# A change to a kernel

A Trainium2 kernel in raw Bass. Each change is traced through the code before it is run; then its result is given, and at the end why.

## The inputs

From the reference program:

~~~python
kernel_name = 'mk_gnn_ffn_d4_gnn_r16_d9afd5'
~~~

The reference program's inputs, by name, type and shape:

~~~text
x: float32 [625, 512]
src: int32 [20000]
dst: int32 [20000]
edge_type_32: int32 [20000]
edge_weight: float32 [20000]
edge_weight1: float32 [20000, 1]
L0_gnn_weight: float32 [8, 512, 512]
L0_gnn_bias: float32 [512]
L0_ffn_Wg: float32 [512, 16]
L0_ffn_bg: float32 [16]
L0_ffn_We: float32 [16, 512, 512]
L0_ffn_be: float32 [16, 512]
L1_gnn_W_conv: float32 [512, 128]
L1_gnn_b_conv: float32 [128]
L1_gnn_W_lin: float32 [128, 512]
L1_gnn_b_lin: float32 [512]
L1_ffn_gate_weight: float32 [1, 512, 8]
L1_ffn_experts: float32 [8, 512, 512]
L2_gnn_bases: float32 [8, 512, 512]
L2_gnn_w_comp: float32 [32, 8]
L2_gnn_h_bias: float32 [512]
L2_ffn_W_ih: float32 [4, 2048, 512]
L2_ffn_W_hh: float32 [4, 2048, 512]
L2_ffn_b_ih: float32 [4, 2048]
L2_ffn_b_hh: float32 [4, 2048]
L2_ffn_W_sel: float32 [4, 1536]
L2_ffn_b_sel: float32 [4]
L3_gnn_W1: float32 [512, 1024]
L3_gnn_att_src1: float32 [4, 256]
L3_gnn_att_dst1: float32 [4, 256]
L3_gnn_b1: float32 [1024]
L3_gnn_W2: float32 [1024, 1024]
L3_gnn_att_src2: float32 [4, 256]
L3_gnn_att_dst2: float32 [4, 256]
L3_gnn_b2: float32 [1024]
L3_gnn_fcW: float32 [1024, 512]
L3_gnn_fcb: float32 [512]
L3_ffn_r_w1: float32 [512, 128]
L3_ffn_r_b1: float32 [128]
L3_ffn_r_w2: float32 [128, 3]
L3_ffn_r_b2: float32 [3]
L3_ffn_wq0: float32 [512, 512]
L3_ffn_wk0: float32 [512, 512]
L3_ffn_wv0: float32 [512, 512]
L3_ffn_wo0: float32 [512, 512]
L3_ffn_wq1: float32 [512, 512]
L3_ffn_wk1: float32 [512, 256]
L3_ffn_wv1: float32 [512, 256]
L3_ffn_wo1: float32 [512, 512]
L3_ffn_wq2: float32 [512, 512]
L3_ffn_wk2: float32 [512, 64]
L3_ffn_wv2: float32 [512, 64]
L3_ffn_wo2: float32 [512, 512]
~~~

## The kernel

This version passes the check below. Parts that the changes do not touch are left out, as marked.

~~~python
from contextlib import ExitStack
import concourse.bass as bass
from concourse import mybir
from concourse.alu_op_type import AluOpType as ALU
F32 = mybir.dt.float32
F16 = mybir.dt.float16
BF16 = mybir.dt.bfloat16
U32 = mybir.dt.uint32
I32 = mybir.dt.int32
ACT = mybir.ActivationFunctionType
X_AXIS = mybir.AxisListType.X
RMAX = bass.bass_isa.ReduceOp.absmax
N = 625
D = 512
R = 125
NT = N // R
KC = D // 128
# ... lines 18 to 25 left out
    B = Buffers()
    B.I = I
    def sb(name, shape, dt):
        return ctx.enter_context(nc.sbuf_tensor(name, shape, dt))
    def sem(name):
        return ctx.enter_context(nc.semaphore(name))
    B.x = sb("x", [R, NT, D], F32)
    B.xn_full = sb("xn", [128, NT * D], F32)
    B.xn = B.xn_full[0:R, :].rearrange("p (j d) -> p j d", j=NT)
    B.xnT = sb("xnT", [128, KC * N], F32)
    B.ident = sb("ident", [128, 128], F32)
    B.iota_h = sb("iota_h", [R, N], F16)
    B.iota_f = sb("iota_f", [R, N], F32)
    B.ones = sb("ones", [128, 128], F32)
    B.zero = sb("zero", [128, 512], BF16)
    B.srci = sb("srci", [R, ET], I32)
    B.w = sb("w", [R, ET], F32)
    B.srcf = sb("srcf", [R, ET], F32)
    B.dstf = sb("dstf", [R, ET], F32)
    B.cnt = sb("cnt", [R, NT, N], F32)
    B.wdeg = sb("wdeg", [R, NT], F32)
    B.stats = sb("ln_stats_sb", [R, NT, 6], F32)
    B.mv = sb("ln_mv", [R, NT, 2], F32)
    B.var = sb("ln_var_sb", [R, NT], F32)
    B.root = sb("ln_root", [R, NT], F32)
    B.rstd = sb("ln_rstd_sb", [R, NT], F32)
    B.bank = [ctx.enter_context(nc.psum_tensor(f"bank{i}", [128, 512], F32)) for i in range(8)]
    B.ln_stats, B.ln_aggr, B.ln_rstd, B.ln_norm, B.ln_turn, B.ln_xnT, B.ln_var, B.ln_sqrt = [
        sem(n) for n in ("ln_stats", "ln_aggr", "ln_rstd", "ln_norm", "ln_turn", "ln_xnT", "ln_var", "ln_sqrt")]
    B.ln_calls = 0
    return B
def load_constants(nc, B):
    I = B.I
    with ExitStack() as ctx:
        loaded = ctx.enter_context(nc.semaphore("const_loaded"))
        block = ctx.enter_context(nc.Block())
        @block.sync
        def _(sp):
            sp.dma_start(B.x[:], I["x"].rearrange("(j p) d -> p j d", p=R)).then_inc(loaded, 16)
            sp.dma_start(B.ident[:], I["c_ident"]).then_inc(loaded, 16)
            sp.wait_ge(loaded, 32)
        @block.vector
        def _(dve):
            nc.vector.memset(B.ones[:], 1.0)
            nc.vector.memset(B.zero[:], 0.0)
        @block.gpsimd
        def _(pool):
            nc.gpsimd.iota(B.iota_f[:], [[1, N]], base=0, channel_multiplier=0,
                           allow_small_or_imprecise_dtypes=True)
            nc.gpsimd.iota(B.iota_h[:], [[1, N]], base=0, channel_multiplier=0,
                           allow_small_or_imprecise_dtypes=True)
# ... lines 77 to 107 left out
        def _(pe):
            for j in range(NT):
                pe.wait_ge(B.ln_norm, base + j + 1)
                for c in range(KC):
                    t = nc.tensor.transpose(B.bank[j][:, c * R:(c + 1) * R],
                                            B.xn[:, j, c * 128:(c + 1) * 128], B.ident[0:R, 0:R])
                t.then_inc(B.ln_turn, 1)
        @block.scalar
        def _(act):
            act.wait_ge(B.ln_var, call + 1)
            nc.scalar.activation(B.root[:], B.var[:], ACT.Sqrt).then_inc(B.ln_sqrt, 1)
            for j in range(NT):
                act.wait_ge(B.ln_turn, base + j + 1)
                nc.scalar.copy(B.xnT[:].rearrange("p (c n) -> p c n", c=KC)[:, :, j * R:(j + 1) * R],
                               B.bank[j][:, 0:KC * R].rearrange("p (c n) -> p c n", c=KC)).then_inc(B.ln_xnT, 1)
def count_edges(nc, ctx, B):
    I = B.I
    def sb(name, shape, dt):
        return here.enter_context(nc.sbuf_tensor(name, shape, dt))
    def sem(name):
        return nc.alloc_semaphore(name)
    (loaded, cast, wsplit, hot_ready, hot_used, wcols, done) = [
        sem("cnt_" + n) for n in "loaded cast wsplit hot_ready hot_used wcols done".split()]
    evac = sem("cnt_evac")
    S = N + 3
# ... lines 133 to 139 left out
        block = here.enter_context(nc.Block())
# ... lines 141 to 143 left out
        def _(sp):
            for dst, name in ((B.srci, "src"), (dsti, "dst"), (B.w, "edge_weight")):
                sp.dma_start(dst[:], I[name].rearrange("(p k) -> p k", p=R)).then_inc(loaded, 16)
# ... lines 147 to 195 left out
def chebyshev(nc, ctx, B):
    I = B.I
    K = I["L0_gnn_weight"].shape[0]
    def sb(name, shape, dt):
        return here.enter_context(nc.sbuf_tensor(name, shape, dt))
    def sem(name):
        return nc.alloc_semaphore(name)
# ... lines 203 to 206 left out
    w_loaded = (w_loaded0, w_loaded1)
    xnT = B.xnT[:].rearrange("p (c n) -> p c n", c=KC)
    with ExitStack() as here:
        wk = sb("cheb_w", [128, 2, KC, D], F32)
        bias = sb("cheb_bias", [1, D], F32)
# ... lines 212 to 219 left out
        block = here.enter_context(nc.Block())
        @block.sync
        def _(sp):
            sp.dma_start(bias[:], I["L0_gnn_bias"].rearrange("(a d) -> a d", a=1)).then_inc(bias_loaded, 16)
            for i, k in enumerate(reversed(range(K))):
                if i >= 2:
                    sp.wait_ge(w_used, i - 1)
                sp.dma_start(wk[:, i % 2], I["L0_gnn_weight"][k].rearrange("(c p) n -> p c n", p=128)
                             ).then_inc(w_loaded[i % 2], 16)
# ... lines 229 to 276 left out
        def _(act):
            act.wait_ge(dinv_step, 3)
            nc.scalar.activation(root[:], deg[:], ACT.Sqrt).then_inc(root_done, 1)
# ... lines 280 to 322 left out
def route_expert(nc, ctx, B):
    I = B.I
    EX = I["L0_ffn_Wg"].shape[1]
    def sb(name, shape, dt):
        return here.enter_context(nc.sbuf_tensor(name, shape, dt))
    def sem(name):
        return nc.alloc_semaphore(name)
# ... lines 330 to 333 left out
    xnT = B.xnT[:].rearrange("p (c n) -> p c n", c=KC)
    with ExitStack() as here:
# ... lines 336 to 344 left out
        score = sb("route_score", [1, EX], F32)
        total_e = sb("route_total_e", [1, 1], F32)
        inv = sb("route_inv", [1, 1], F32)
        best = sb("route_best", [1, 8], F32)
        pick = sb("route_pick", [1, 8], U32)
        gate = sb("route_gate", [1, 1], F32)
        gates = sb("route_gates", [R, 1], F32)
        block = here.enter_context(nc.Block())
# ... lines 353 to 386 left out
        def _(act):
            act.wait_ge(top_step, 4)
            nc.scalar.activation(score[:], logit[:], ACT.Exp, bias=neg_top[:], accum_out=total_e[:]
                                 ).then_inc(exp_done, 1)
# ... lines 391 to 413 left out
def gcn(nc, ctx, B):
    I = B.I
    H = I["L1_gnn_W_conv"].shape[1]
    def sb(name, shape, dt):
        return here.enter_context(nc.sbuf_tensor(name, shape, dt))
    def sem(name):
        return nc.alloc_semaphore(name)
    (loaded, deg_step, root_done, rsqrt_step, h_done, h_scaled, h_stored, idx_kept, hot_ready,
     hot_used, agg_done, agg_kept, bias_ready, bias_done, out_done) = [sem("gcn_" + n) for n in (
         "loaded deg_step root_done rsqrt_step h_done h_scaled h_stored idx_kept hot_ready "
         "hot_used agg_done agg_kept bias_ready bias_done out_done").split()]
# ... lines 425 to 427 left out
    xnT = B.xnT[:].rearrange("p (c n) -> p c n", c=KC)
    with ExitStack() as here:
# ... lines 430 to 442 left out
        hot = sb("gcn_hot", [R, 2, N], F32)
        aggT = sb("gcn_aggT", [H, N], F32)
        block = here.enter_context(nc.Block())
        @block.sync
        def _(sp):
            sp.dma_start(wc[:], I["L1_gnn_W_conv"].rearrange("(c p) h -> p c h", p=128)).then_inc(loaded, 16)
            sp.dma_start(wl[:], I["L1_gnn_W_lin"]).then_inc(loaded, 16)
            sp.dma_start(bc[:], I["L1_gnn_b_conv"].rearrange("(h a) -> h a", a=1)).then_inc(loaded, 16)
            sp.dma_start(bl[:], I["L1_gnn_b_lin"].rearrange("(a d) -> a d", a=1)).then_inc(loaded, 16)
            sp.wait_ge(h_scaled, NT)
            sp.dma_start(h_dram.rearrange("(j p) h -> p j h", p=R), h[:]).then_inc(h_stored, 16)
# ... lines 454 to 466 left out
        def _(dve):
# ... lines 468 to 481 left out
            def hots(k, b):
# ... lines 483 to 511 left out
        def _(act):
            act.wait_ge(deg_step, 3)
            nc.scalar.activation(root[:], deg[:], ACT.Sqrt).then_inc(root_done, 1)
# ... lines 515 to 549 left out
def choose_experts(nc, ctx, B):
    I = B.I
# ... lines 552 to 554 left out
    def sb(name, shape, dt):
        return here.enter_context(nc.sbuf_tensor(name, shape, dt))
    def sem(name):
        return nc.alloc_semaphore(name)
    (g_loaded, w_loaded0, w_loaded1, logit_done, step, sum_done, gates_ready, gatesT_done, pick_step, taken_ready,
     taken_done, prod_done, added) = [sem("choose_" + n) for n in (
         "g_loaded w_loaded0 w_loaded1 logit_done step sum_done gates_ready gatesT_done pick_step taken_ready "
         "taken_done prod_done added").split()]
    w_loaded = (w_loaded0, w_loaded1)
    xnT = B.xnT[:].rearrange("p (c n) -> p c n", c=KC)
# ... lines 565 to 579 left out
        block = here.enter_context(nc.Block())
# ... lines 581 to 686 left out
def relational(nc, ctx, B):
    with nc.sbuf_tensor("rel_largest", [128, L2_BASES + 2], F32) as largest:
        B.largest = largest
# ... lines 690 to 695 left out
def relational_rows(nc, ctx, B):
    I = B.I
    NB = I["L2_gnn_bases"].shape[0]
# ... lines 699 to 704 left out
    def sb(name, shape, dt):
        return here.enter_context(nc.sbuf_tensor(name, shape, dt))
    def sem(name):
        return nc.alloc_semaphore(name)
    (comp_loaded, mix_ready, filled, kept_v, kept_a, last_stored, base_looked) = [sem("rel_" + n) for n in (
        "comp_loaded mix_ready filled kept_v kept_a last_stored base_looked").split()]
    w_loaded = [sem(f"rel_w_loaded{b}") for b in range(NB)]
# ... lines 712 to 715 left out
    B.rel_h = nc.dram_tensor("rel_h", (N * NR, D), F32, kind="Internal").ap()
    xnT = B.xnT[:].rearrange("p (c n) -> p c n", c=KC)
# ... lines 718 to 734 left out
        block = here.enter_context(nc.Block())
# ... lines 736 to 887 left out
BUFS = 4
def relational_sum(nc, ctx, B):
    I = B.I
    NR = I["c_w_compT"].shape[1]
    NB = L2_BASES
    def sb(name, shape, dt):
        return here.enter_context(nc.sbuf_tensor(name, shape, dt))
    def sem(name):
        return nc.alloc_semaphore(name)
# ... lines 897 to 902 left out
    with ExitStack() as here:
        et = sb("sum_et", [R, ET], I32)
        norm = sb("sum_norm", [R, ET], F32)
        bias = sb("sum_bias", [1, D], F32)
# ... lines 907 to 911 left out
        hot = sb("sum_hot", [R, BUFS, N], F16)
        mx = sb("sum_mx", [128, 3], F32)
        mxa = sb("sum_mxa", [128, 3], F32)
        bound = sb("sum_bound", [128, 1], F32)
        expo = sb("sum_expo", [128, 1], I32)
        code = sb("sum_code", [128, 2], I32)
        bits = sb("sum_bits", [128, 2], I32)
        scale, inv = bits[0:R, 0:1].bitcast(F32), bits[0:R, 1:2].bitcast(F32)
        block = here.enter_context(nc.Block())
        @block.sync
        def _(sp):
            sp.dma_start(et[:], I["edge_type_32"].rearrange("(p k) -> p k", p=R)).then_inc(loaded, 16)
            sp.dma_start(norm[:], I["edge_weight1"].rearrange("(p k) a -> p (k a)", p=R)).then_inc(loaded, 16)
            sp.dma_start(bias[:], I["L2_gnn_h_bias"].rearrange("(a d) -> a d", a=1)).then_inc(loaded, 16)
# ... lines 926 to 1000 left out
        def _(act):
            act.wait_ge(norm_ready, 1)
            with act.Fori(0, ET // SLOTS) as g:
                for i in range(SLOTS):
# ... lines 1005 to 1010 left out
                    nc.scalar.activation(parts[:, i % BUFS, 0, :], rows[:, i, :], ACT.Copy,
                                         scale=norm[:, bass.ds(k, 1)]).then_inc(hi_ready, 1)
# ... lines 1013 to 1033 left out
CELLS = 4
# ... lines 1035 to 1042 left out
PIECES = 16
# ... lines 1044 to 1049 left out
def lstm(nc, ctx, B):
    with ExitStack() as here:
        def sb(name, shape, dt):
            return here.enter_context(nc.sbuf_tensor("lstm_" + name, shape, dt))
        L = Buffers()
        L.raw = sb("w", [128, BLOCKS + SHIFT, 512], F32)
        L.inv = sb("inv_scale", [128, 1], F32)
# ... lines 1057 to 1063 left out
def lstm_inputs(nc, ctx, B, L):
    I = B.I
    def sb(name, shape, dt):
        return here.enter_context(nc.sbuf_tensor("xg_" + name, shape, dt))
    def sem(name):
        return nc.alloc_semaphore("xg_" + name)
    (b_loaded, w_bias, bias_step, bias_stored, counts_kept, done, hi_ready, rest_ready, mid_ready, lo_ready, lx_done,
     lx_kept, lx_stored, max_step, max_all, scale_step, scale_ready, high_ready, low_ready) = [sem(n) for n in (
         "b_loaded w_bias bias_step bias_stored counts_kept done hi_ready rest_ready mid_ready lo_ready lx_done "
         "lx_kept lx_stored max_step max_all scale_step scale_ready high_ready low_ready").split()]
    w_loaded = [sem(f"w_loaded{i}") for i in range(2)]
    piece_loaded = [sem(f"piece_loaded{i}") for i in range(PIECES)]
    stored = [sem(f"stored{i}") for i in range(4)]
    GROUPS = GATES * 4
    TILES = GROUPS * NT
    PER = BLOCKS // PIECES
    B.xg = nc.dram_tensor("lstm_xg", (GROUPS, STEPS, 3, 512), BF16, kind="Internal").ap()
    B.bias = nc.dram_tensor("lstm_bias", (GROUPS, 3, 512), BF16, kind="Internal").ap()
    B.lx = nc.dram_tensor("lstm_lx", (STEPS, CELLS), F32, kind="Internal").ap()
    B.cnt_kept = nc.dram_tensor("lstm_cnt", (R, NT, N), F32, kind="Internal").ap()
    xnT = B.xnT[:].rearrange("p (c n) -> p c n", c=KC)
# ... lines 1085 to 1090 left out
    split = L.raw[:].bitcast(F16).rearrange("p n (a k) -> p n a k", a=2)
    with ExitStack() as here:
        w = sb("w", [128, 2, KC, 512], F32)
        ws = sb("ws", [128, KC, CELLS], F32)
        bs = sb("bs", [1, CELLS], F32)
        lx = sb("lx_sb", [R, NT, CELLS], F32)
        mx = sb("mx", [128, PIECES], F32)
        mx1 = sb("mx1", [128, 1], F32)
        mxa = sb("mxa", [128, 1], F32)
        expo = sb("expo", [128, 1], I32)
        code = sb("code", [128, 2], I32)
        bits = sb("bits", [128, 2], I32)
        scale = bits[:, 0:1].bitcast(F32)
        block = here.enter_context(nc.Block())
# ... lines 1105 to 1252 left out
def lstm_steps(nc, ctx, B, L):
    I = B.I
    def sb(name, shape, dt):
        return here.enter_context(nc.sbuf_tensor("step_" + name, shape, dt))
    def sem(name):
        return nc.alloc_semaphore("step_" + name)
# ... lines 1259 to 1270 left out
    score = B.bank[4][0:1, 0:8]
    halves = [(c, a) for c in range(KC) for a in range(2)]
    with ExitStack() as here:
# ... lines 1274 to 1280 left out
        pick = sb("pick", [1, 8], U32)
# ... lines 1282 to 1287 left out
        block = here.enter_context(nc.Block())
# ... lines 1289 to 1291 left out
        def _(sp):
            def load(k, slot):
                for a in range(3):
                    sp.dma_start(xg[16 * a:16 * a + 16, bass.ds(slot * XG_CHUNK, XG_CHUNK), :],
                                 B.xg[:, bass.ds(k * XG_CHUNK, XG_CHUNK), a, :]).then_inc(xg_loaded, 16)
# ... lines 1297 to 1312 left out
        def _(pool):
            def keep(t, n):
                pool.wait_ge(h_ready, n)
                nc.gpsimd.tensor_copy(L.h[:, bass.ds(t * 4, 4)], state[:, 4:8]).then_inc(h_kept, 1)
            keep(0, 1)
            with pool.Fori(1, STEPS) as t:
                keep(t, t + 1)
# ... lines 1320 to 1495 left out
        def _(pe):
            for m in range(NT):
                for c in range(KC):
                    last = nc.tensor.transpose(B.bank[m][0:R, c * 128:(c + 1) * 128], h[:, m * R:(m + 1) * R, c],
                                               B.ident[:])
                last.then_inc(turned, 1)
# ... lines 1502 to 1510 left out
HEADS = 4
HID = 256
HH = HEADS * HID
def graph_attention(nc, ctx, B):
    I = B.I
    with ExitStack() as here:
        def sb(name, shape, dt):
            return here.enter_context(nc.sbuf_tensor(name, shape, dt))
# ... lines 1519 to 1525 left out
        xnT = B.xnT[:].rearrange("p (c n) -> p c n", c=KC)
# ... lines 1527 to 1531 left out
def add_self_loops(nc, ctx, B, G):
    loaded, looped = [nc.alloc_semaphore("loops_" + n) for n in ("loaded", "looped")]
    with nc.Block() as block:
        @block.sync
        def _(sp):
            sp.dma_start(G.sel[:], B.I["c_sel4"].rearrange("h (a r) -> h a r", a=HEADS)).then_inc(loaded, 16)
            sp.wait_ge(loaded, 16)
# ... lines 1539 to 1546 left out
def gat_layer(nc, ctx, B, G, layer, inT, kc):
    I = B.I
    def sb(name, shape, dt):
        return here.enter_context(nc.sbuf_tensor(f"gat{layer}_" + name, shape, dt))
    def sem(name):
        return nc.alloc_semaphore(f"gat{layer}_" + name)
    (w_loaded, v_loaded, h_done, h_kept, step, a_ready, aT_done, aT_ready, row_done, e_ready, leaked, masked, top_ready,
     exp_ready, p_ready, p_turned, pT_kept_a, pT_kept_v, out_done, scaled, kept) = [sem(n) for n in (
         "w_loaded v_loaded h_done h_kept step a_ready aT_done aT_ready row_done e_ready leaked masked top_ready "
         "exp_ready p_ready p_turned pT_kept_a pT_kept_v out_done scaled kept").split()]
    with ExitStack() as here:
        w = sb("w", [128, kc, HH], F32)
        att = sb("att", [R, 2, HH], F32)
        bias = sb("bias", [R, HH], F32)
# ... lines 1561 to 1569 left out
        pT = sb("pT", [R, 2, NT, R], F32)
        total = sb("total", [R, 4], F32)
        inv = sb("inv", [R, 4], F32)
        res = sb("res", [R, 2, HID], F32)
        block = here.enter_context(nc.Block())
        TILES = [(hd, m) for hd in range(HEADS) for m in range(NT)]
        M = len(TILES)
# ... lines 1577 to 1587 left out
        def _(pe):
# ... lines 1589 to 1610 left out
            def turn(i):
# ... lines 1612 to 1641 left out
        def _(act):
# ... lines 1643 to 1657 left out
            def expo(i):
                act.wait_ge(top_ready, 2 * i + 2)
                if i >= 2:
                    act.wait_ge(p_turned, i - 1)
                nc.scalar.activation(p[:, i % 2, :], em[:, i % 2, :], ACT.Exp, bias=neg_top[:, i % 2:i % 2 + 1]
                                     ).then_inc(exp_ready, 1)
            def keep_turned(i):
                act.wait_ge(p_turned, i + 1)
                if i >= 2:
                    act.wait_ge(out_done, i - 1)
                nc.scalar.copy(pT[:, i % 2, 0:4, :].rearrange("p t r -> p (t r)"), B.bank[4][0:R, 0:500]
                               ).then_inc(pT_kept_a, 1)
# ... lines 1670 to 1685 left out
        def _(dve):
# ... lines 1687 to 1705 left out
            def row_max(i):
                dve.wait_ge(masked, i + 1)
                if i >= 2:
                    dve.wait_ge(exp_ready, i - 1)
                nc.vector.tensor_reduce(top[:, i % 2:i % 2 + 1], em[:, i % 2, :], X_AXIS, ALU.max).then_inc(top_ready, 1)
# ... lines 1711 to 1713 left out
            def weigh(i):
                hd, m = TILES[i]
                dve.wait_ge(exp_ready, i + 1)
                nc.vector.tensor_tensor_reduce(p[:, i % 2, :], p[:, i % 2, :], B.cnt[:, m, :], 1.0, 0.0, ALU.mult,
                                               ALU.add, total[:, i % 4:i % 4 + 1]).then_inc(p_ready, 1)
            def keep_turned(i):
                dve.wait_ge(p_turned, i + 1)
                if i >= 2:
                    dve.wait_ge(out_done, i - 1)
                nc.vector.tensor_copy(pT[:, i % 2, 4, :], B.bank[5][0:R, 0:R]).then_inc(pT_kept_v, 1)
            def finish(i):
                hd, m = TILES[i]
                s = slice(i % 4, i % 4 + 1)
                dve.wait_ge(p_ready, i + 1)
                nc.vector.tensor_scalar(total[:, s], total[:, s], 1e-16, None, ALU.add).then_inc(step, 1)
                dve.wait_ge(step, 2 * NT + 2 * i + 1)
                nc.vector.reciprocal(inv[:, s], total[:, s]).then_inc(step, 1)
                dve.wait_ge(step, 2 * NT + 2 * i + 2)
                dve.wait_ge(out_done, i + 1)
                if i >= 2:
                    dve.wait_ge(kept, i - 1)
                nc.vector.scalar_tensor_tensor(out=res[:, i % 2, :], in0=B.bank[6 + i % 2][0:R, 0:HID],
                                               scalar=inv[:, s], in1=bias[:, hd * HID:(hd + 1) * HID],
                                               op0=ALU.mult, op1=ALU.add).then_inc(scaled, 1)
            leak(0)
            for i in range(M + 3):
# ... lines 1740 to 1745 left out
                if 2 <= i <= M + 1:
                    keep_turned(i - 2)
# ... lines 1748 to 1750 left out
        def _(pool):
            for i, (hd, m) in enumerate(TILES):
                pool.wait_ge(leaked, i + 1)
                if i >= 2:
                    pool.wait_ge(exp_ready, i - 1)
                nc.gpsimd.tensor_tensor(em[:, i % 2, :], leaky[:, i % 2, :], G.absent[:, m, :], ALU.add
                                        ).then_inc(masked, 1)
def gat_turn(nc, ctx, B, G, layer):
    turned, kept_a, kept_v = [nc.alloc_semaphore(f"gat_turn{layer}_{n}")
                              for n in ("turned", "kept_a", "kept_v")]
    C = HH // 128
    with nc.Block() as block:
        @block.tensor
        def _(pe):
            for c in range(C):
# ... lines 1766 to 1768 left out
                for m in range(NT):
                    b = 2 * (c % 4)
                    o = B.bank[b][:, m * R:(m + 1) * R] if m < 4 else B.bank[b + 1][:, 0:R]
                    last = nc.tensor.transpose(o, G.out[:, m, c * 128:(c + 1) * 128], B.ident[0:R, 0:R])
                last.then_inc(turned, 1)
        @block.scalar
        def _(act):
            for c in range(C):
                act.wait_ge(turned, c + 1)
                nc.scalar.copy(G.outT[:, c, 0:500], B.bank[2 * (c % 4)][:, 0:500]).then_inc(kept_a, 1)
        @block.vector
        def _(dve):
            for c in range(C):
                dve.wait_ge(turned, c + 1)
                nc.vector.tensor_copy(G.outT[:, c, 500:N], B.bank[2 * (c % 4) + 1][:, 0:R]).then_inc(kept_v, 1)
def gat_head(nc, ctx, B, G):
    I = B.I
    loaded, done = [nc.alloc_semaphore("fc_" + n) for n in ("loaded", "done")]
    C = HH // 128
    with ExitStack() as here:
        w = here.enter_context(nc.sbuf_tensor("fc_w", [128, C, D], F32))
        bias = here.enter_context(nc.sbuf_tensor("fc_bias", [1, D], F32))
        block = here.enter_context(nc.Block())
        @block.sync
        def _(sp):
            sp.dma_start(w[:], I["L3_gnn_fcW"].rearrange("(c p) n -> p c n", p=128)).then_inc(loaded, 16)
            sp.dma_start(bias[:], I["L3_gnn_fcb"].rearrange("(a d) -> a d", a=1)).then_inc(loaded, 16)
        @block.tensor
        def _(pe):
            pe.wait_ge(loaded, 32)
            for m in range(NT):
                nc.tensor.matmul(B.bank[m][0:R, :], B.ones[0:1, 0:R], bias[:], start=True, stop=False)
                for c in range(C):
                    last = nc.tensor.matmul(B.bank[m][0:R, :], G.outT[:, c, m * R:(m + 1) * R], w[:, c, :],
                                            start=False, stop=(c == C - 1))
                last.then_inc(done, 1)
        @block.vector
        def _(dve):
            for m in range(NT):
                dve.wait_ge(done, m + 1)
                nc.vector.tensor_tensor(B.x[:, m, :], B.x[:, m, :], B.bank[m][0:R, :], ALU.add)
AH = 8
DK = D // AH
KV = (8, 4, 1)
def routed_attention(nc, ctx, B):
    I = B.I
    NK = len(KV)
    def sb(name, shape, dt):
# ... lines 1817 to 1834 stand in the diff
        r2 = sb("r2", [128, NK], F32)
        rb2 = sb("rb2", [1, NK], F32)
        total = sb("total", [128, KC], F32)
        mean = sb("mean", [128, KC], F32)
        hidden = sb("hidden", [128, 1], F32)
        logit = sb("logit", [1, 8], F32)
        top = sb("top", [1, 8], F32)
        neg_top = sb("neg_top", [1, 1], F32)
# ... lines 1843 to 1864 stand in the diff
            sp.dma_start(r1[:], I["L3_ffn_r_w1"].rearrange("(c p) n -> p c n", p=128)).then_inc(r_loaded, 16)
# ... lines 1866 to 1878 stand in the diff
            nc.vector.tensor_reduce(total[:], xnT, X_AXIS, ALU.add).then_inc(mean_step, 1)
            dve.wait_ge(mean_step, 2)
            nc.vector.tensor_scalar(mean[:], total[:], 1.0 / N, None, ALU.mult).then_inc(mean_step, 1)
            dve.wait_ge(logit_done, 1)
            nc.vector.tensor_copy(logit[:, 0:NK], B.bank[1][0:1, 0:NK]).then_inc(pick_step, 1)
            dve.wait_ge(pick_step, 1)
            nc.vector.max(top[:], logit[:]).then_inc(pick_step, 1)
            dve.wait_ge(pick_step, 2)
            nc.vector.tensor_scalar(neg_top[:], top[:, 0:1], -1.0, None, ALU.mult).then_inc(pick_step, 1)
# ... lines 1888 to 1967 stand in the diff
            nc.scalar.activation(hidden[:], B.bank[0][:, 0:1], ACT.Relu, bias=rb1[:]).then_inc(hidden_ready, 1)
            act.wait_ge(pick_step, 3)
# ... lines 1970 to 2007 stand in the diff
            pe.wait_ge(mean_step, 3)
            for c in range(KC):
                last = nc.tensor.matmul(B.bank[0][:, 0:1], r1[:, c, :], mean[:, c:c + 1], start=(c == 0),
                                        stop=(c == KC - 1))
            last.then_inc(hidden_done, 1)
# ... lines 2013 to 2103 stand in the diff
            if stage is not count_edges:
# ... lines 2105 to 2111 stand in the diff
    out["c_ident"] = np.eye(128, dtype=np.float32)
    out["c_w_compT"] = np.ascontiguousarray(out.pop("L2_gnn_w_comp").T)
    out["c_same16"] = np.tile(np.eye(16, dtype=np.float32), (8, 1))
    out["c_sel4"] = np.kron(np.eye(4, dtype=np.float32), np.ones((1, 125), np.float32))
    order = [1, 2, 0, 3]
    w = out.pop("L2_ffn_W_ih").reshape(4, 4, 4, 4, 32, 4, 128)[:, order]
    out["c_w_ih"] = np.ascontiguousarray(w.transpose(1, 2, 6, 5, 0, 3, 4).reshape(16, 128, 4, 512))
    w = out.pop("L2_ffn_W_hh").reshape(4, 4, 4, 4, 32, 4, 4, 32)[:, order]
    out["c_w_hh"] = np.ascontiguousarray(w.transpose(0, 5, 7, 6, 2, 1, 3, 4).reshape(4, 128, 16, 512))
    for name in ("b_ih", "b_hh"):
        b = out.pop("L2_ffn_" + name).reshape(4, 4, 4, 4, 32)[:, order]
        out["c_" + name] = np.ascontiguousarray(b.transpose(1, 2, 0, 3, 4).reshape(16, 512))
    rows = np.zeros((128, 4, 128), np.float32)
    for n in range(16):
# ... lines 2126 to 2131 stand in the diff
    out["c_w_sel_state"] = np.ascontiguousarray(np.concatenate([c, h], 2))
    out["c_w_sel_x"] = np.ascontiguousarray(w[:, 1024:].reshape(4, 4, 128).transpose(2, 1, 0))
    return out
def kernel(**inputs):
    import numpy as _np
    import concourse.bacc as _bacc
    from concourse import mybir as _mybir
    from concourse.bass_utils import run_bass_kernel_spmd as _run
    nc = _bacc.Bacc("TRN2", target_bir_lowering=False, num_devices=1)
    arrays, aps = {}, {}
    for name, a in lay_out(inputs).items():
        arrays[f"in_{name}"] = a
        aps[name] = nc.dram_tensor(f"in_{name}", a.shape, _mybir.dt.from_np(a.dtype), kind="ExternalInput").ap()
    out = nc.dram_tensor("out_0", (625, 512), _mybir.dt.from_np(_np.dtype("float32")), kind="ExternalOutput").ap()
    program(nc, aps, out)
    r = _run(nc, [arrays], core_ids=[0])
    return r.results[0]["out_0"]
~~~

## The check

Each version is built for the chip and then run in the instruction-level simulator with its race detector on. The run must end, and the outputs must be finite and agree with the reference within bounds. A version can fail by a data race, a semaphore race, a deadlock, NaN or inf, wrong values, a read of memory that it has not written, or a refusal by the build. The simulator fills memory that was never written with NaN and refuses most reads of bytes that still belong to an earlier tile.

## Change 1, to the kernel above

~~~diff
--- before.py
+++ after.py
@@ -1817,18 +1817,29 @@
         return here.enter_context(nc.sbuf_tensor("att_" + name, shape, dt))
     def sem(name):
         return nc.alloc_semaphore("att_" + name)
-    (r_loaded, mean_step, hidden_done, hidden_ready, logit_done, pick_step, exp_done, hot_ready, hot_wide,
-     hot_kept, w_mixed, added, qk_done, qk_kept, v_done, v_kept, s_done, max_step, max_ready, exp_ready, inv_step,
-     inv_ready, p_ready, p_turned, pT_kept_a, pT_kept_v, o_done, o_kept, out_done) = [sem(n) for n in (
-         "r_loaded mean_step hidden_done hidden_ready logit_done pick_step exp_done hot_ready hot_wide "
-         "hot_kept w_mixed added qk_done qk_kept v_done v_kept s_done max_step max_ready exp_ready inv_step "
-         "inv_ready p_ready p_turned pT_kept_a pT_kept_v o_done o_kept out_done").split()]
-    STAGES = 3
-    w_loaded = [sem(f"w_loaded{i}") for i in range(STAGES)]
+    (r_loaded, mean_step, hidden_done, hidden_ready, logit_done, pick_step, exp_done, picked, wq_loaded, wk_loaded,
+     wv_loaded, wo_loaded, qk_done, qk_kept, qk_tail_kept, v_done, v_kept, s_done, max_step, max_ready, exp_ready,
+     p_turned, pT_kept_a, pT_kept_v, o_done, inv_ready, o_kept, o_turned, oT_kept, out_done, added,
+     out_stored) = [sem(n) for n in (
+         "r_loaded mean_step hidden_done hidden_ready logit_done pick_step exp_done picked wq_loaded wk_loaded "
+         "wv_loaded wo_loaded qk_done qk_kept qk_tail_kept v_done v_kept s_done max_step max_ready exp_ready "
+         "p_turned pT_kept_a pT_kept_v o_done inv_ready o_kept o_turned oT_kept out_done added "
+         "out_stored").split()]
     xnT = B.xnT[:].rearrange("p (c n) -> p c n", c=KC)
-    PAIRS = [(w, i) for w in "qkvo" for i in range(NK)]
-    TILES = [(hd, m) for hd in range(AH) for m in range(NT)]
+    TILES = [(hd, m) for m in range(NT) for hd in range(AH)]
     M = len(TILES)
+    S_SLOTS = 3
+    def score_big(i):
+        return B.bank[i % 3][0:R, 0:500]
+    def score_tail(i):
+        j = i // 2 % 2
+        return B.bank[3][0:R, j * R:(j + 1) * R] if i % 2 == 0 else B.bank[6][0:R, (2 + j) * R:(3 + j) * R]
+    def turn_big(i):
+        return B.bank[4 + i % 2][0:R, 0:500]
+    def turn_tail(i):
+        return B.bank[3][0:R, (2 + i % 2) * R:(3 + i % 2) * R]
+    def sums(i):
+        return B.bank[6][0:R, (i % 3) * (DK + 1):(i % 3 + 1) * (DK + 1)]
     with ExitStack() as here:
         r1 = sb("r1", [128, KC, 128], F32)
         rb1 = sb("rb1", [128, 1], F32)
@@ -1843,22 +1854,20 @@
         score = sb("score", [1, 8], F32)
         best = sb("best", [1, 8], F32)
         pick = sb("pick", [1, 8], U32)
-        pickf = sb("pickf", [1, 1], F32)
-        hot = sb("hot", [1, NK], F32)
-        hots = sb("hots", [128, NK], F32)
-        wstage = sb("wstage", [128, STAGES, KC, D], F32)
-        wmix = sb("wmix", [128, 4, KC, D], F32)
+        wk = sb("wk", [128, KC, D], F32)
+        wq = sb("wq", [128, KC, D], F32)
+        wv = sb("wv", [128, KC, D], F32)
+        wo = sb("wo", [128, KC, D], F32)
         qT = sb("qT", [128, KC, N], F32)
         kT = sb("kT", [128, KC, N], F32)
-        v = sb("v", [R, NT, D], F32)
-        mx = sb("mx", [R, 2, 2], F32)
-        nmx = sb("nmx", [R, 2], F32)
-        p = sb("p", [R, 2, N], F32)
-        s2 = sb("s2", [R, 2, 2], F32)
-        ssum = sb("ssum", [R, 2], F32)
-        inv = sb("inv", [R, 2], F32)
-        pT = sb("pT", [R, 2, NT, N], F32)
-        oT = sb("oT", [128, KC, N], F32)
+        v = sb("v", [R, NT, AH, DK + 1], F32)
+        mx = sb("mx", [R, S_SLOTS, 2], F32)
+        nmx = sb("nmx", [R, S_SLOTS], F32)
+        p = sb("p", [R, S_SLOTS, N], F32)
+        pT = sb("pT", [R, 2, NT, R], F32)
+        inv = sb("inv", [R, 4], F32)
+        o = sb("o", [R, 2, D], F32)
+        oT = sb("oT", [128, 2, KC, R], F32)
         block = here.enter_context(nc.Block())
         @block.sync
         def _(sp):
@@ -1866,13 +1875,19 @@
             sp.dma_start(rb1[:], I["L3_ffn_r_b1"].rearrange("(p a) -> p a", a=1)).then_inc(r_loaded, 16)
             sp.dma_start(r2[:], I["L3_ffn_r_w2"]).then_inc(r_loaded, 16)
             sp.dma_start(rb2[:], I["L3_ffn_r_b2"].rearrange("(a d) -> a d", a=1)).then_inc(r_loaded, 16)
-            for n, (w, i) in enumerate(PAIRS):
-                width = KV[i] * DK if w in "kv" else D
-                if n >= STAGES:
-                    sp.wait_ge(w_mixed, n - STAGES + 1)
-                sp.dma_start(wstage[:, n % STAGES, :, 0:width],
-                             I[f"L3_ffn_w{w}{i}"].rearrange("(c p) n -> p c n", p=128)
-                             ).then_inc(w_loaded[n % STAGES], 16)
+            sp.wait_ge(picked, 1)
+            e = sp.value_load(pick[0:1, 0:1], min_val=0, max_val=NK - 1)
+            def load(name, dst, loaded):
+                sp.dma_start(dst[:], I[name].rearrange("e (c p) n -> p (e c) n", p=128)[:, bass.ds(e * KC, KC), :]
+                             ).then_inc(loaded, 16)
+            load("c_wk", wk, wk_loaded)
+            load("c_wq", wq, wq_loaded)
+            load("c_wv", wv, wv_loaded)
+            load("c_wo", wo, wo_loaded)
+            for m in range(NT):
+                sp.wait_ge(added, m + 1)
+                sp.dma_start(B.out_rows[:, m, :], B.x[:, m, :]).then_inc(out_stored, 16)
+            sp.wait_ge(out_stored, 16 * NT)
         @block.vector
         def _(dve):
             nc.vector.memset(logit[:], -BIG).then_inc(mean_step, 1)
@@ -1888,80 +1903,54 @@
             dve.wait_ge(exp_done, 1)
             nc.vector.max(best[:], score[:]).then_inc(pick_step, 1)
             dve.wait_ge(pick_step, 4)
-            nc.vector.max_index(pick[:], best[:], score[:]).then_inc(pick_step, 1)
-            dve.wait_ge(pick_step, 5)
-            nc.vector.tensor_copy(pickf[:], pick[:, 0:1]).then_inc(pick_step, 1)
-            dve.wait_ge(pick_step, 6)
-            nc.vector.tensor_scalar(hot[:], B.iota_f[0:1, 0:NK], pickf[:], None, ALU.is_equal).then_inc(hot_ready, 1)
-            dve.wait_ge(hot_wide, 1)
-            nc.vector.tensor_copy(hots[:], B.bank[2][:, 0:NK]).then_inc(hot_kept, 1)
-            dve.wait_ge(hot_kept, 1)
-            for n, (w, i) in enumerate(PAIRS):
-                dve.wait_ge(w_loaded[n % STAGES], 16 * (n // STAGES + 1))
-                kv = KV[i] if w in "kv" else AH
-                if i > 0:
-                    dve.wait_ge(w_mixed, n)
-                rep = AH // kv
-                for c in range(KC):
-                    whole = wmix[:, n // NK, c, :].rearrange("p (g r d) -> p g r d", g=kv, r=rep)
-                    heads = wstage[:, n % STAGES, c, 0:kv * DK].rearrange("p (g d) -> p g d", g=kv)
-                    for r in range(rep):
-                        out = whole[:, :, r, :]
-                        if i == 0:
-                            last = nc.vector.tensor_scalar(out, heads, hots[:, 0:1], None, ALU.mult)
-                        else:
-                            last = nc.vector.scalar_tensor_tensor(out=out, in0=heads, scalar=hots[:, i:i + 1],
-                                                                  in1=out, op0=ALU.mult, op1=ALU.add)
-                last.then_inc(w_mixed, 1)
+            nc.vector.max_index(pick[:], best[:], score[:]).then_inc(picked, 1)
+            nc.vector.memset(v[:, :, :, DK:DK + 1], 1.0).then_inc(v_kept, 1)
             for n in range(2 * KC):
                 dve.wait_ge(qk_done, n + 1)
-                dst = (qT, kT)[n // KC]
-                b = 2 * (n % 2)
-                nc.vector.tensor_copy(dst[:, n % KC, 500:N], B.bank[b + 1][:, 0:R]).then_inc(v_kept, 1)
+                dst = (kT, qT)[n // KC]
+                nc.vector.tensor_copy(dst[:, n % KC, 500:N], B.bank[2 * (n % 2) + 1][:, 0:R]).then_inc(qk_tail_kept, 1)
             for m in range(NT):
                 dve.wait_ge(v_done, m + 1)
-                nc.vector.tensor_copy(v[:, m, :], B.bank[4 + m % 4][0:R, :]).then_inc(v_kept, 1)
+                nc.vector.tensor_copy(v[:, m, :, 0:DK], B.bank[4 + m % 4][0:R, :].rearrange("p (h d) -> p h d", h=AH)
+                                      ).then_inc(v_kept, 1)
             def row_max(i):
-                b, s = 2 * (i % 2), slice(i % 2, i % 2 + 1)
+                j = i % S_SLOTS
                 dve.wait_ge(s_done, i + 1)
-                nc.vector.tensor_reduce(mx[:, i % 2, 0:1], B.bank[b][0:R, 0:500], X_AXIS, ALU.max).then_inc(max_step, 1)
-                nc.vector.tensor_reduce(mx[:, i % 2, 1:2], B.bank[b + 1][0:R, 0:R], X_AXIS, ALU.max
-                                        ).then_inc(max_step, 1)
+                nc.vector.tensor_reduce(mx[:, j, 0:1], score_big(i), X_AXIS, ALU.max).then_inc(max_step, 1)
+                nc.vector.tensor_reduce(mx[:, j, 1:2], score_tail(i), X_AXIS, ALU.max).then_inc(max_step, 1)
                 dve.wait_ge(max_step, 2 * i + 2)
-                nc.vector.tensor_scalar(nmx[:, s], mx[:, i % 2, 0:1], mx[:, i % 2, 1:2], -(DK ** -0.5), ALU.max,
+                nc.vector.tensor_scalar(nmx[:, j:j + 1], mx[:, j, 0:1], mx[:, j, 1:2], -(DK ** -0.5), ALU.max,
                                         ALU.mult).then_inc(max_ready, 1)
-            def normalize(i):
-                s = slice(i % 2, i % 2 + 1)
-                dve.wait_ge(exp_ready, i + 1)
-                nc.vector.tensor_tensor(ssum[:, s], s2[:, i % 2, 0:1], s2[:, i % 2, 1:2], ALU.add).then_inc(inv_step, 1)
-                dve.wait_ge(inv_step, 2 * i + 1)
-                nc.vector.reciprocal(inv[:, s], ssum[:, s]).then_inc(inv_step, 1)
-                dve.wait_ge(inv_step, 2 * i + 2)
-                nc.vector.tensor_scalar(p[:, i % 2, :], p[:, i % 2, :], inv[:, s], None, ALU.mult).then_inc(p_ready, 1)
             def keep_turned(i):
+                dve.wait_ge(p_turned, i + 1)
+                if i >= 2:
+                    dve.wait_ge(o_done, i - 1)
+                nc.vector.tensor_copy(pT[:, i % 2, 4, :], turn_tail(i)).then_inc(pT_kept_v, 1)
+            def keep_sums(i):
                 hd, m = TILES[i]
-                dve.wait_ge(p_turned, i + 1)
-                if hd >= 2:
-                    dve.wait_ge(o_done, hd - 1)
-                nc.vector.tensor_copy(pT[:, hd % 2, 4, m * R:(m + 1) * R], B.bank[5][0:R, 0:R]).then_inc(pT_kept_v, 1)
-            def keep_out(hd):
-                dve.wait_ge(o_done, hd + 1)
-                lo = DK * (hd % 2)
-                nc.vector.tensor_copy(oT[lo:lo + DK, hd // 2, 500:N], B.bank[7][lo:lo + DK, 0:R]).then_inc(o_kept, 1)
-            for i in range(M + 2):
-                if i >= 2:
-                    keep_turned(i - 2)
-                    if (i - 2) % NT == 1 and i - 2 > NT:
-                        keep_out((i - 2) // NT - 1)
-                if 1 <= i <= M:
-                    normalize(i - 1)
+                s = slice(i % 4, i % 4 + 1)
+                dve.wait_ge(o_done, i + 1)
+                nc.vector.reciprocal(inv[:, s], sums(i)[:, DK:DK + 1]).then_inc(inv_ready, 1)
+                if m >= 2 and hd == 0:
+                    dve.wait_ge(o_turned, m - 1)
+                dve.wait_ge(inv_ready, i + 1)
+                nc.vector.tensor_scalar(o[:, m % 2, hd * DK:(hd + 1) * DK], sums(i)[:, 0:DK], inv[:, s], None, ALU.mult
+                                        ).then_inc(o_kept, 1)
+            def add_out(m):
+                dve.wait_ge(out_done, m + 1)
+                nc.vector.tensor_tensor(B.x[:, m, :], B.x[:, m, :], B.bank[7][0:R, :], ALU.add).then_inc(added, 1)
+            row_max(0)
+            row_max(1)
+            for i in range(M + 1):
+                if i + 2 < M:
+                    row_max(i + 2)
                 if i < M:
-                    row_max(i)
-            keep_out(AH - 1)
-            for m in range(NT):
-                dve.wait_ge(out_done, m + 1)
-                nc.vector.tensor_tensor(B.x[:, m, :], B.x[:, m, :], B.bank[m % 4][0:R, :], ALU.add
-                                        ).then_inc(added, 1)
+                    keep_turned(i)
+                if i >= 1:
+                    keep_sums(i - 1)
+                if i >= AH and i % AH == 6:
+                    add_out(i // AH - 1)
+            add_out(NT - 1)
         @block.scalar
         def _(act):
             act.wait_ge(hidden_done, 1)
@@ -1970,38 +1959,34 @@
             nc.scalar.activation(score[:], logit[:], ACT.Exp, bias=neg_top[:]).then_inc(exp_done, 1)
             for n in range(2 * KC):
                 act.wait_ge(qk_done, n + 1)
-                dst = (qT, kT)[n // KC]
+                dst = (kT, qT)[n // KC]
                 nc.scalar.copy(dst[:, n % KC, 0:500], B.bank[2 * (n % 2)][:, 0:500]).then_inc(qk_kept, 1)
             def expo(i):
-                b = 2 * (i % 2)
+                j = i % S_SLOTS
                 act.wait_ge(max_ready, i + 1)
-                if i >= 2:
-                    act.wait_ge(p_turned, i - 1)
-                    act.wait_ge(inv_step, 2 * (i - 2) + 1)
-                nc.scalar.activation(p[:, i % 2, 0:500], B.bank[b][0:R, 0:500], ACT.Exp, bias=nmx[:, i % 2:i % 2 + 1],
-                                     scale=DK ** -0.5, accum_out=s2[:, i % 2, 0:1])
-                nc.scalar.activation(p[:, i % 2, 500:N], B.bank[b + 1][0:R, 0:R], ACT.Exp,
-                                     bias=nmx[:, i % 2:i % 2 + 1], scale=DK ** -0.5, accum_out=s2[:, i % 2, 1:2]
+                if i >= S_SLOTS:
+                    act.wait_ge(p_turned, i - S_SLOTS + 1)
+                nc.scalar.activation(p[:, j, 0:500], score_big(i), ACT.Exp, bias=nmx[:, j:j + 1], scale=DK ** -0.5)
+                nc.scalar.activation(p[:, j, 500:N], score_tail(i), ACT.Exp, bias=nmx[:, j:j + 1], scale=DK ** -0.5
                                      ).then_inc(exp_ready, 1)
             def keep_turned(i):
-                hd, m = TILES[i]
                 act.wait_ge(p_turned, i + 1)
-                if hd >= 2:
-                    act.wait_ge(o_done, hd - 1)
-                nc.scalar.copy(pT[:, hd % 2, 0:4, m * R:(m + 1) * R],
-                               B.bank[4][0:R, 0:500].rearrange("p (t r) -> p t r", t=4)).then_inc(pT_kept_a, 1)
-            def keep_out(hd):
-                act.wait_ge(o_done, hd + 1)
-                lo = DK * (hd % 2)
-                nc.scalar.copy(oT[lo:lo + DK, hd // 2, 0:500], B.bank[6][lo:lo + DK, 0:500]).then_inc(o_kept, 1)
-            for i in range(M + 2):
                 if i >= 2:
-                    keep_turned(i - 2)
-                    if (i - 2) % NT == 1 and i - 2 > NT:
-                        keep_out((i - 2) // NT - 1)
-                if i < M:
-                    expo(i)
-            keep_out(AH - 1)
+                    act.wait_ge(o_done, i - 1)
+                nc.scalar.copy(pT[:, i % 2, 0:4, :].rearrange("p t r -> p (t r)"), turn_big(i)).then_inc(pT_kept_a, 1)
+            def keep_oT(m):
+                act.wait_ge(o_turned, m + 1)
+                if m >= 2:
+                    act.wait_ge(out_done, m - 1)
+                nc.scalar.copy(oT[:, m % 2].rearrange("p c r -> p (c r)"), B.bank[7][:, 0:500]).then_inc(oT_kept, 1)
+            expo(0)
+            for i in range(M):
+                if i + 1 < M:
+                    expo(i + 1)
+                keep_turned(i)
+                if i >= AH and i % AH == 2:
+                    keep_oT(i // AH - 1)
+            keep_oT(NT - 1)
         @block.tensor
         def _(pe):
             pe.wait_ge(r_loaded, 64)
@@ -2013,91 +1998,95 @@
             pe.wait_ge(hidden_ready, 1)
             nc.tensor.matmul(B.bank[1][0:1, 0:NK], B.ones[0:1, 0:1], rb2[:], start=True, stop=False)
             nc.tensor.matmul(B.bank[1][0:1, 0:NK], hidden[:], r2[:], start=False, stop=True).then_inc(logit_done, 1)
-            pe.wait_ge(hot_ready, 1)
-            nc.tensor.matmul(B.bank[2][:, 0:NK], B.ones[0:1, :], hot[:], start=True, stop=True).then_inc(hot_wide, 1)
-            pe.wait_ge(hot_kept, 1)
+            pe.wait_ge(wk_loaded, 16)
             for n in range(2 * KC):
-                which, c2 = n // KC, n % KC
-                pe.wait_ge(w_mixed, NK * (which + 1))
+                c2 = n % KC
+                if n == KC:
+                    pe.wait_ge(wq_loaded, 16)
                 if n >= 2:
                     pe.wait_ge(qk_kept, n - 1)
-                    pe.wait_ge(v_kept, n - 1)
+                    pe.wait_ge(qk_tail_kept, n - 1)
                 b = 2 * (n % 2)
                 for c in range(KC):
-                    wt = wmix[:, which, c, c2 * 128:(c2 + 1) * 128]
+                    wt = (wk, wq)[n // KC][:, c, c2 * 128:(c2 + 1) * 128]
                     nc.tensor.matmul(B.bank[b][:, 0:500], wt, xnT[:, c, 0:500], start=(c == 0), stop=(c == KC - 1))
                     last = nc.tensor.matmul(B.bank[b + 1][:, 0:R], wt, xnT[:, c, 500:N], start=(c == 0),
                                             stop=(c == KC - 1))
                 last.then_inc(qk_done, 1)
-            pe.wait_ge(w_mixed, 3 * NK)
+            pe.wait_ge(wv_loaded, 16)
             for m in range(NT):
                 if m >= 4:
-                    pe.wait_ge(v_kept, 2 * KC + m - 3)
+                    pe.wait_ge(v_kept, m - 2)
                 for c in range(KC):
-                    last = nc.tensor.matmul(B.bank[4 + m % 4][0:R, :], xnT[:, c, m * R:(m + 1) * R], wmix[:, 2, c, :],
+                    last = nc.tensor.matmul(B.bank[4 + m % 4][0:R, :], xnT[:, c, m * R:(m + 1) * R], wv[:, c, :],
                                             start=(c == 0), stop=(c == KC - 1))
                 last.then_inc(v_done, 1)
             pe.wait_ge(qk_kept, 2 * KC)
-            pe.wait_ge(v_kept, 2 * KC + NT)
+            pe.wait_ge(qk_tail_kept, 2 * KC)
             def scores(i):
                 hd, m = TILES[i]
-                lo, b = DK * (hd % 2), 2 * (i % 2)
-                if i >= 2:
-                    pe.wait_ge(exp_ready, i - 1)
+                lo = DK * (hd % 2)
+                if i >= S_SLOTS:
+                    pe.wait_ge(exp_ready, i - S_SLOTS + 1)
                 q = qT[lo:lo + DK, hd // 2, m * R:(m + 1) * R]
-                nc.tensor.matmul(B.bank[b][0:R, 0:500], q, kT[lo:lo + DK, hd // 2, 0:500], start=True, stop=True)
-                nc.tensor.matmul(B.bank[b + 1][0:R, 0:R], q, kT[lo:lo + DK, hd // 2, 500:N], start=True, stop=True
+                nc.tensor.matmul(score_big(i), q, kT[lo:lo + DK, hd // 2, 0:500], start=True, stop=True)
+                nc.tensor.matmul(score_tail(i), q, kT[lo:lo + DK, hd // 2, 500:N], start=True, stop=True
                                  ).then_inc(s_done, 1)
             def turn(i):
-                pe.wait_ge(p_ready, i + 1)
-                if i >= 1:
-                    pe.wait_ge(pT_kept_a, i)
-                    pe.wait_ge(pT_kept_v, i)
+                pe.wait_ge(exp_ready, i + 1)
+                if i >= 2:
+                    pe.wait_ge(pT_kept_a, i - 1)
+                    pe.wait_ge(pT_kept_v, i - 1)
                 for t in range(NT):
-                    o = B.bank[4][0:R, t * R:(t + 1) * R] if t < 4 else B.bank[5][0:R, 0:R]
-                    last = nc.tensor.transpose(o, p[:, i % 2, t * R:(t + 1) * R], B.ident[0:R, 0:R])
+                    dst = turn_big(i)[:, t * R:(t + 1) * R] if t < 4 else turn_tail(i)
+                    last = nc.tensor.transpose(dst, p[:, i % S_SLOTS, t * R:(t + 1) * R], B.ident[0:R, 0:R])
                 last.then_inc(p_turned, 1)
-            def sum_head(hd):
-                lo = DK * (hd % 2)
-                pe.wait_ge(pT_kept_a, NT * (hd + 1))
-                pe.wait_ge(pT_kept_v, NT * (hd + 1))
-                if hd >= 1:
-                    pe.wait_ge(o_kept, 2 * hd)
+            def sum_values(i):
+                hd, m = TILES[i]
+                pe.wait_ge(pT_kept_a, i + 1)
+                pe.wait_ge(pT_kept_v, i + 1)
+                if i >= 3:
+                    pe.wait_ge(o_kept, i - 2)
                 for t in range(NT):
-                    vt = v[:, t, hd * DK:(hd + 1) * DK]
-                    nc.tensor.matmul(B.bank[6][lo:lo + DK, 0:500], vt, pT[:, hd % 2, t, 0:500], start=(t == 0),
-                                     stop=(t == NT - 1))
-                    last = nc.tensor.matmul(B.bank[7][lo:lo + DK, 0:R], vt, pT[:, hd % 2, t, 500:N],
-                                            start=(t == 0), stop=(t == NT - 1))
+                    last = nc.tensor.matmul(sums(i), pT[:, i % 2, t, :], v[:, t, hd, :], start=(t == 0),
+                                            stop=(t == NT - 1))
                 last.then_inc(o_done, 1)
+            def turn_out(m):
+                pe.wait_ge(o_kept, AH * (m + 1))
+                if m >= 1:
+                    pe.wait_ge(added, m)
+                for c in range(KC):
+                    last = nc.tensor.transpose(B.bank[7][:, c * R:(c + 1) * R], o[:, m % 2, c * 128:(c + 1) * 128],
+                                               B.ident[0:R, 0:R])
+                last.then_inc(o_turned, 1)
+            def project(m):
+                pe.wait_ge(oT_kept, m + 1)
+                for c in range(KC):
+                    last = nc.tensor.matmul(B.bank[7][0:R, :], oT[:, m % 2, c, :], wo[:, c, :], start=(c == 0),
+                                            stop=(c == KC - 1))
+                last.then_inc(out_done, 1)
             scores(0)
             scores(1)
-            for i in range(M):
-                turn(i)
-                if i + 2 < M:
-                    scores(i + 2)
-                if i % NT == 0 and i > 0:
-                    sum_head(i // NT - 1)
-            sum_head(AH - 1)
-            pe.wait_ge(o_kept, 2 * AH)
-            pe.wait_ge(w_mixed, 4 * NK)
-            for m in range(NT):
-                if m >= 4:
-                    pe.wait_ge(added, m - 3)
-                for c in range(KC):
-                    last = nc.tensor.matmul(B.bank[m % 4][0:R, :], oT[:, c, m * R:(m + 1) * R], wmix[:, 3, c, :],
-                                            start=(c == 0), stop=(c == KC - 1))
-                last.then_inc(out_done, 1)
-def store(nc, ctx, B, out):
-    stored = nc.alloc_semaphore("out_stored")
-    with nc.Block() as block:
-        @block.sync
-        def _(sp):
-            sp.dma_start(out.rearrange("(j p) d -> p j d", p=R), B.x[:]).then_inc(stored, 16)
-            sp.wait_ge(stored, 16)
+            pe.wait_ge(v_kept, NT + 1)
+            scores(2)
+            pe.wait_ge(wo_loaded, 16)
+            for i in range(M + 1):
+                if i < M:
+                    turn(i)
+                if i + S_SLOTS < M:
+                    scores(i + S_SLOTS)
+                if i >= 1:
+                    sum_values(i - 1)
+                if i >= AH and i % AH == 2:
+                    turn_out(i // AH - 1)
+                if i >= AH and i % AH == 4:
+                    project(i // AH - 1)
+            turn_out(NT - 1)
+            project(NT - 1)
 def program(nc, I, out):
     with ExitStack() as ctx:
         B = allocate(nc, ctx, I)
+        B.out_rows = out.rearrange("(j p) d -> p j d", p=R)
         load_constants(nc, B)
         for stage in (count_edges, chebyshev, route_expert, gcn, choose_experts, relational, lstm, graph_attention,
                       routed_attention):
@@ -2105,7 +2094,6 @@
                 layernorm(nc, B)
             with nc.cleanup_on_exit():
                 stage(nc, ctx, B)
-        store(nc, ctx, B, out)
 def lay_out(inputs):
     import numpy as np
     out = {k: np.ascontiguousarray(v) for k, v in inputs.items()}
@@ -2126,6 +2114,9 @@
         rows[n:48:16, n // 4, 32 * (n % 4)] = 1.0
         rows[64 + 3 * n:64 + 3 * n + 3, n // 4, 32 * (n % 4)] = 1.0
     out["c_xg_rows"] = rows
+    for name in "qkvo":
+        ws = [out.pop(f"L3_ffn_w{name}{i}") for i in range(3)]
+        out["c_w" + name] = np.stack([np.repeat(w.reshape(512, -1, 64), 512 // w.shape[1], 1).reshape(512, 512) for w in ws])
     w = out.pop("L2_ffn_W_sel")
     h, c = (w[:, i * 512:(i + 1) * 512].reshape(4, 4, 4, 32).transpose(1, 3, 0, 2).reshape(128, 4, 4)
             for i in range(2))
~~~

### Trace

1. The hunks in order.
- Hunk 1: new semaphore names, `TILES` now m-major, M = 40, `S_SLOTS = 3`, and helpers that pack PSUM. `score_big` uses banks 0-2, `score_tail` uses bank 3 (even i) or bank 6 (odd i), `turn_big` uses banks 4-5, `turn_tail` uses bank 3, and `sums` uses bank 6.
- Hunk 2: `wstage`/`wmix` are replaced by `wk, wq, wv, wo`; `v` gains a 65th column; `p` has 3 slots; `o` and `oT` have 2.
- Hunk 3 (sync): `value_load` of `pick`, four weight loads, per-m stores.
- Hunk 4 (vector): the mixing goes; a memset of the v column, `keep_sums` and `add_out` come in.
- Hunk 5 (scalar): three-slot `expo`, and `keep_oT` reading bank 7.
- Hunk 6 (tensor): new waits, `sum_values`, `turn_out`, `project`; `store` is removed.
- Hunks 7 to 9: `B.out_rows`, the `store` call dropped, `c_w*` stacks built on the host.

2. Weights. `np.repeat(w.reshape(512, -1, 64), 512 // w.shape[1], 1)` repeats each kv head consecutively. Widths 512, 256, 64 give repeats 1, 2, 8, which matches the old `"p (g r d)"` view. `"e (c p) n -> p (e c) n"` merges e and c, since e steps 4 × 128 rows and c steps 128. `bass.ds(e * KC, KC)` then picks expert e. `picked` is raised by `max_index`, and sp waits on it before the load. This closes.

3. Space. `wstage` (24 KiB), `wmix` (32 KiB) and a large `pT` go, while four 8 KiB weights come in, so the total shrinks.

4. q/k phase. n = 2 waits for `qk_kept` 1 and `qk_tail_kept` 1, which covers banks 0 and 1 of n = 0. n = 7 waits for 6 and 6. Afterwards both are waited to 8, so banks 0-3 are free and `qT`, `kT` are complete.

5. v phase. Tile m goes to `B.bank[4 + m % 4][0:R, :]`: banks 4, 5, 6, 7, then 4 again. `v_kept` counts the memset as 1 and the copy of tile m as m + 2. For m = 4, `pe.wait_ge(v_kept, m - 2)` is 2, meaning tile 0 was copied out of bank 4. That reuse is right. At this point the copies of tiles 1, 2 and 3 need not have happened.

6. What PE issues next: waits on `qk_kept` 8 and `qk_tail_kept` 8, then `scores(0)`, `scores(1)`, and only then `pe.wait_ge(v_kept, NT + 1)`. For `scores(0)`, the big part is bank 0 and the tail is bank 3 columns 0:125, both free by step 4. For `scores(1)`, the big part is bank 1. Its tail has i odd and j = 1 // 2 % 2 = 0, so it is `B.bank[6][0:R, 250:375]`. Does anything still need bank 6? v tile m = 2 lives in bank 6, columns 0:512, and DVE reads it by `tensor_copy(v[:, m, :, 0:DK], B.bank[4 + m % 4]...)`.

7. Is there an indirect order between that copy and `scores(1)`? The copy of tile 2 raises `v_kept` to 4. Before `scores(1)`, PE has waited for `v_kept` only to 2. The `qk_tail_kept` increments all precede the v copies on DVE, so they say nothing about them. `if i >= S_SLOTS` is false for i = 1. The tile 2 copy waits for `v_done` 3, which only places it after its own matmuls. Thus the PE write of bank 6, partitions 0:125, columns 250:375, and the DVE read of the same bytes have no edge. Columns 250:375 are part of heads 3 to 5 of v tile 2. The printed lines show the whole path between these instructions, so nothing unseen can order them.

8. Timing is no closure. After tile 2, PE does four matmuls for tile 3, four for tile 4, and `scores(0)`, while DVE does its copies. The copy may often finish first, yet that is luck. A race detector looks for the missing edge.

9. A second bank question: may PE write one bank while DVE or ACT reads other columns of it? `turn(1)` writes bank 3 columns 375:500 after `exp_ready` 2. `row_max(2)` and `expo(2)` read bank 3 columns 125:250 (i = 2, j = 1). Neither is ordered with `turn(1)`. The Trainium skill's PSUM page says two engines on one bank × quadrant collide even at disjoint columns. Bank 6 has the same exposure between `sum_values` and the odd score tails. This is the same class of fault.

10. Accumulation flags. `start=True` of a score tail in bank 6 clears the bits of the whole bank, per the Trainium skill's PSUM page. The five matmuls of `sum_values` are issued together in PE order, with no tail between them, so no partial sum is cut. This closes.

11. Slots in the main loop.
- `scores(i)` waits for `exp_ready` i - 2, which frees big slot i - 3 and tail slot i - 4.
- `expo(i)` waits for `p_turned` i - 2, freeing `p`.
- `turn(i)` waits for the keeps of i - 2.
- `sum_values(i)` waits for `o_kept` i - 2, freeing the sum of i - 3.
- `keep_turned(i)` waits for `o_done` i - 1, freeing `pT`.
All agree with their depths.

12. Deadlock. At i = 10 PE runs `turn_out(0)` needing `o_kept` 8, which DVE gives at its i = 8. ACT's `keep_oT(0)` follows `expo(11)` and `keep_turned(10)`. PE projects at i = 12, and DVE adds at i = 14. At the end, `turn_out(4)` needs `o_kept` 40 (DVE i = 40) and `added` 4 (DVE i = 38). No cycle exists. Bank 7 passes PE, ACT, PE, DVE with a wait at each hand-over.

13. Stores. sp waits for `added` m + 1 before each row block and ends on `out_stored` 80, so the removed `store` loses no ordering.

14. Weighing: build, loads, slots and liveness hold. The first unordered pair is the tail of `scores(1)` in bank 6 against the copy of v tile 2. It overlaps in bytes and lacks an edge on every schedule, and the shared banks 3 and 6 add further exposures. Wrong values would only be a consequence. The forecast is a data race.

Verdict before the run: it fails with a data race (chance of passing: 6 in 100).

### Result

The version failed with a data race.

~~~text
PsumBankConflict: PSUM bank conflict (core 0): PE WRITE(bank6) and the earlier DVE READ(bank6) both use PSUM bank 6, partitions 0-31, and nothing orders them: the earlier instruction is DVE instruction #10461 and engine PE is only synchronized with DVE instructions through #10459.
Prior Instruction I-11179 : DVE TensorCopy wait:S[att_v_done]>=3 out=[dt.float32@att_v_set+1040:[[2600, 125], [65, 8], [1, 64]]] in=[dt.float32@bank6_set:[[512, 125], [1, 512]]]  update:S[att_v_kept]++1
Current Instruction I-12101 :  PE Matmult out=[dt.float32@bank6_set+250:[[512, 125], [1, 125]]] in=[dt.float32@att_kT_set+160500:[[2500, 64], [1, 125]], dt.float32@att_qT_set+160000:[[2500, 64], [1, 125]]] start_tensor_calc=True stop_tensor_calc=True tile_size=(64, 128) tile_position=(64, 0)  update:S[att_s_done]++1
~~~

## Trying a fix

Steps 6 and 7 found it: `scores(1)` writes `bank6_set+250` while DVE instruction #10461, the tile 2 copy waiting `att_v_done`>=3, is unordered; PE knows DVE through #10459. Step 9's shared banks need the cure too: whole score banks, and turn and sum waits covering the previous keep.

~~~diff
--- before.py
+++ after.py
@@ -1831,12 +1831,11 @@
     S_SLOTS = 3
     def score_big(i):
-        return B.bank[i % 3][0:R, 0:500]
+        return B.bank[2 * (i % 2)][0:R, 0:500]
     def score_tail(i):
-        j = i // 2 % 2
-        return B.bank[3][0:R, j * R:(j + 1) * R] if i % 2 == 0 else B.bank[6][0:R, (2 + j) * R:(3 + j) * R]
+        return B.bank[2 * (i % 2) + 1][0:R, 0:R]
     def turn_big(i):
-        return B.bank[4 + i % 2][0:R, 0:500]
+        return B.bank[4][0:R, 0:500]
     def turn_tail(i):
-        return B.bank[3][0:R, (2 + i % 2) * R:(3 + i % 2) * R]
+        return B.bank[5][0:R, 0:R]
     def sums(i):
         return B.bank[6][0:R, (i % 3) * (DK + 1):(i % 3 + 1) * (DK + 1)]
@@ -2027,6 +2026,6 @@
                 hd, m = TILES[i]
                 lo = DK * (hd % 2)
-                if i >= S_SLOTS:
-                    pe.wait_ge(exp_ready, i - S_SLOTS + 1)
+                if i >= 2:
+                    pe.wait_ge(exp_ready, i - 1)
                 q = qT[lo:lo + DK, hd // 2, m * R:(m + 1) * R]
                 nc.tensor.matmul(score_big(i), q, kT[lo:lo + DK, hd // 2, 0:500], start=True, stop=True)
@@ -2035,7 +2034,7 @@
             def turn(i):
                 pe.wait_ge(exp_ready, i + 1)
-                if i >= 2:
-                    pe.wait_ge(pT_kept_a, i - 1)
-                    pe.wait_ge(pT_kept_v, i - 1)
+                if i >= 1:
+                    pe.wait_ge(pT_kept_a, i)
+                    pe.wait_ge(pT_kept_v, i)
                 for t in range(NT):
                     dst = turn_big(i)[:, t * R:(t + 1) * R] if t < 4 else turn_tail(i)
@@ -2046,6 +2045,6 @@
                 pe.wait_ge(pT_kept_a, i + 1)
                 pe.wait_ge(pT_kept_v, i + 1)
-                if i >= 3:
-                    pe.wait_ge(o_kept, i - 2)
+                if i >= 1:
+                    pe.wait_ge(o_kept, i)
                 for t in range(NT):
                     last = nc.tensor.matmul(sums(i), pT[:, i % 2, t, :], v[:, t, hd, :], start=(t == 0),
~~~

Scores stay in banks 0-3, freed by `expo(i - 2)`; turns use banks 4 and 5, freed by the previous keeps; sums use bank 6, freed by `o_kept` i. Every cross-engine reuse then has an edge. The tighter waits could deadlock, but each awaited operation depends only on PE work issued earlier. `p` keeps three slots. A fault hidden in left-out code or in the output phase is the remaining risk, which looks small. Chance of passing: 88 in 100.

The patched version passed the check.

The patched version passed the simulator check; it was not run on a chip. The patch cures the fault by keeping scores out of banks 4 to 7. It gives up the third score slot in PSUM, the second turn slot and two outstanding sums; `p` keeps three slots. No run tested the turn and sum hunks alone, so their need is argued from the code. The `i % 3` columns in `sums` now serve no purpose.

## Why change 1 failed

The rule is in the check's message and in the Trainium skill's PSUM page: two engines that use one bank × quadrant must be ordered, whatever the columns. Before the change `pe.wait_ge(v_kept, 2 * KC + NT)` stood ahead of every score, and scores used banks 0-3 alone. A chip can be harmed: overlapping accesses raise `PSUM_COLLISION` with wrong reads, and PE can overwrite v columns not yet copied. Whether the timing overlaps was not run.

The trace in hindsight. The forecast was right. Steps 5 to 7 decided it, with the exact pair, bank and columns that the message prints.

Step 1 is false at "Hunks 7 to 9": the diff has eight hunks. `B.out_rows` stands in the sixth, the dropped `store` call in the seventh and the `c_w*` stacks in the eighth.

The result settles the missing edge of step 7. Step 9's conflicts in banks 3 and 6 follow from the code, but the message does not name them; in the patched version score tails, turns and sums no longer share a bank. Step 11 counts slots by their columns; by the bank rule, `sum_values(i)` of change 1 was also unordered with the reads of bank 6 in `keep_sums(i - 1)`, which the patch's wait for `o_kept` i orders. The freedom from deadlock in step 12 was not run on the failing version; the patched version, with tighter waits, ran to its end.

To carry over. When a change packs new tiles into PSUM banks that an earlier phase used, work out the bank of each write, the first one included, and check that it is ordered, by the writer's own wait or through other waits, against every other engine's use of that bank on the same quadrants; a wait placed after the write does not order the write after a reader.
